# A change to a kernel

A Trainium2 kernel in Tile. Each change is traced through the code before it is run; then its result is given, and at the end why.

## The inputs

From the reference program:

~~~python
kernel_name = 'mk_adaln_d2_jaxref_r8_933ce2'
~~~

The reference program's inputs, by name, type and shape:

~~~text
L0_attn_hidden_states: float32 [1, 1024, 256]
L0_attn_q_a_w: float32 [192, 256]
L0_attn_q_a_ln_w: float32 [192]
L0_attn_q_b_w: float32 [3072, 192]
L0_attn_kv_a_w: float32 [1088, 256]
L0_attn_kv_a_ln_w: float32 [64]
L0_attn_kv_b_w: float32 [4096, 64]
L0_attn_o_w: float32 [256, 2048]
L0_attn_sp_q_w: float32 [256, 256]
L0_attn_sp_k_w: float32 [256, 256]
L0_attn_sp_v_w: float32 [256, 256]
L0_attn_sp_o_w: float32 [256, 256]
L0_attn_gate_w: float32 [2, 256]
L0_attn_gate_b: float32 [2]
L0_ffn_Wg: float32 [8, 256, 256]
L0_ffn_Wu: float32 [8, 256, 256]
L0_ffn_Wd: float32 [8, 256, 256]
L0_ffn_Wr: float32 [256, 8]
L0_ffn_temperature: float32 [1]
L0_c: float32 [1, 256]
L0_wmod: float32 [256, 1536]
L1_attn_Wq: float32 [256, 256]
L1_attn_bq: float32 [256]
L1_attn_Wk: float32 [256, 256]
L1_attn_bk: float32 [256]
L1_attn_Wv: float32 [256, 256]
L1_attn_bv: float32 [256]
L1_attn_Wo: float32 [256, 256]
L1_attn_bo: float32 [256]
L1_ffn_shared_w1: float32 [2, 256, 176]
L1_ffn_shared_b1: float32 [2, 176]
L1_ffn_shared_w2: float32 [2, 176, 256]
L1_ffn_shared_b2: float32 [2, 256]
L1_ffn_routed_w1: float32 [16, 256, 176]
L1_ffn_routed_b1: float32 [16, 176]
L1_ffn_routed_w2: float32 [16, 176, 256]
L1_ffn_routed_b2: float32 [16, 256]
L1_ffn_centroids: float32 [16, 256]
L1_ffn_bias: float32 [16]
L1_c: float32 [1, 256]
L1_wmod: float32 [256, 1536]
~~~

## The kernel

This version passes the check below.

~~~python
from contextlib import ExitStack
import concourse.bass as bass
import concourse.tile as tile
from concourse import mybir
from concourse.masks import make_causal_mask, make_identity
from concourse._compat import with_exitstack
F32 = mybir.dt.float32
BF16 = mybir.dt.bfloat16
AF = mybir.ActivationFunctionType
ALU = mybir.AluOpType
AX = mybir.AxisListType
P = 128
T = 1024
NT = T // P
HID = 256
NH = 16
DN, DR, DV = 128, 64, 128
QR, KVR = 192, 64
PW = 32
NG = NH * PW // P
LN_EPS, RMS_EPS = 1e-5, 1e-6
NE0 = 8
NE1, TOPK1 = 16, 4
FF1 = 176
ZONE_LO, ZONE_HI, ZONE_C = 0.5 - 0.2876820724517809, 0.5, 0.36787944117144233
MASKED = -1e30
@with_exitstack
def adaln_two_layers(ctx: ExitStack, tc: tile.TileContext, a: dict, out: bass.AP):
    nc = tc.nc
    pool = lambda name, bufs=1, **kw: tc.tile_pool(name=name, bufs=bufs, **kw)
    base = ctx.enter_context(pool("base"))
    small = ctx.enter_context(pool("small", 4))
    tmp = ctx.enter_context(pool("tmp", 2))
    psum = ctx.enter_context(pool("psum", 2, space=bass.MemoryType.PSUM))
    sc_tile = lambda: psum.tile([P, T], F32, tag="sc", name="sc")
    mm_tile = lambda: psum.tile([P, 512], F32, tag="mm", name="mm", bufs=4)
    turn = [0]
    def evacuate(dst, src):
        turn[0] ^= 1
        if turn[0]:
            nc.scalar.copy(dst, src)
        else:
            nc.vector.tensor_copy(dst, src)
    x = base.tile([P, NT, HID], F32, name="x")
    xv = a["x"].rearrange("o (t p) d -> p (o t) d", p=P)
    for i in range(2):
        nc.sync.dma_start(x[:, 4 * i : 4 * i + 4, :], xv[:, 4 * i : 4 * i + 4, :])
    cT = base.tile([P, 4], F32, name="cT")
    nc.sync.dma_start(cT[:, 0:2], a["c0"].rearrange("o (k p) -> p (o k)", p=P))
    nc.sync.dma_start(cT[:, 2:4], a["c1"].rearrange("o (k p) -> p (o k)", p=P))
    ident = base.tile([P, P], F32, name="ident")
    make_identity(nc, ident)
    ident16 = base.tile([P, P], BF16, name="ident16")
    nc.vector.tensor_copy(ident16, ident)
    cmask = base.tile([P, P], F32, name="cmask")
    make_causal_mask(nc, cmask, MASKED)
    mask_q = base.tile([P, P], BF16, name="mask_q")
    nc.vector.tensor_copy(mask_q, cmask)
    nc.gpsimd.memset(cmask, 0.0)
    nc.gpsimd.affine_select(
        out=cmask, in_=cmask, compare_op=ALU.is_ge, fill=MASKED, base=0,
        pattern=[[1, P]], channel_multiplier=-1,
    )
    mask_k = base.tile([P, P], BF16, name="mask_k")
    nc.vector.tensor_copy(mask_k, cmask)
    ranks_first = {}
    for n in (NE0, NE1):
        low = base.tile([P, n, n], F32, tag=f"low{n}", name=f"low{n}")
        nc.gpsimd.memset(low, 1.0)
        nc.gpsimd.affine_select(
            out=low, in_=low, compare_op=ALU.is_ge, fill=0.0, base=-1,
            pattern=[[1, n], [-1, n]], channel_multiplier=0,
        )
        ranks_first[n] = low
    cs = base.tile([P, 4], F32, name="cs")
    nc.scalar.activation(cs, cT, AF.Silu)
    one = base.tile([1, 1], F32, name="one")
    nc.vector.memset(one, 1.0)
    modT, gates_bc, by_token = {}, {}, {}
    def modulation(l, between=None):
        with pool(f"wmod{l}") as wmp:
            wm = wmp.tile([P, 2, 6 * HID], F32, name="wm")
            for i in range(3):
                cols = slice(i * 512, (i + 1) * 512)
                nc.sync.dma_start(wm[:, :, cols], a[f"wmod{l}"].rearrange("(k p) m -> p k m", p=P)[:, :, cols])
            if between is not None:
                between()
            crep = wmp.tile([P, 2, P], F32, name="crep")
            nc.vector.tensor_copy(crep, cs[:, 2 * l : 2 * l + 2].unsqueeze(2).to_broadcast([P, 2, P]))
            mrep = wmp.tile([P, 6 * HID], F32, name="mrep")
            yield
            for i in range(3):
                cols = slice(i * 512, (i + 1) * 512)
                ps = mm_tile()
                for k in range(2):
                    nc.tensor.matmul(ps, crep[:, k, :], wm[:, k, cols], start=(k == 0), stop=(k == 1))
                evacuate(mrep[:, cols], ps)
                yield
            pm = mm_tile()
            for i in (0, 1, 2, 3, 6, 7, 8, 9):
                nc.tensor.matmul(
                    pm[:, i : i + 1], mrep[0:1, i * P : (i + 1) * P], one, start=True, stop=True
                )
            mt = base.tile([P, 12], F32, tag=f"modT{l}", name=f"modT{l}")
            for i in (0, 6):
                nc.vector.tensor_copy(mt[:, i : i + 2], pm[:, i : i + 2])
                nc.vector.tensor_scalar_add(mt[:, i + 2 : i + 4], pm[:, i + 2 : i + 4], 1.0)
            modT[l] = mt
            if l == 1:
                by_token["shift"] = base.tile([P, HID], F32, name="shift_bc")
                nc.vector.tensor_copy(by_token["shift"], mrep[:, 3 * HID : 4 * HID])
                by_token["scale"] = base.tile([P, HID], F32, name="scale_bc")
                nc.vector.tensor_scalar_add(by_token["scale"], mrep[:, 4 * HID : 5 * HID], 1.0)
            g = mrep.rearrange("p (h c m) -> p h c m", h=2, c=3)[:, :, 2, :]
            gb = base.tile([P, 512], F32, tag=f"gbc{l}", name=f"gbc{l}")
            by = gb.rearrange("p (h m) -> p h m", h=2)
            nc.vector.tensor_scalar(by, g, 0.0, 2.0, ALU.is_ge, ALU.mult)
            nc.vector.tensor_scalar_add(gb, gb, -1.0)
            nc.vector.scalar_tensor_tensor(g, g, -1.0, g, ALU.mult, ALU.max)
            nc.vector.scalar_tensor_tensor(by, g, 0.25, by, ALU.max, ALU.mult)
            gates_bc[l] = gb
    hT = base.tile([P, 2, T], F32, name="hT")
    def layernorm(l, which, keep=None):
        mt = modT[l]
        s0 = 6 * which
        for i in range(2):
            st = small.tile([P, 4, 6], F32, name="st")
            mv = small.tile([P, 4, 2], F32, name="mv")
            for t in range(4):
                nc.vector.bn_stats(st[:, t, :], x[:, 4 * i + t, :])
                nc.vector.bn_aggr(mv[:, t, :], st[:, t, :])
            rs = small.tile([P, 4], F32, name="rs")
            nc.vector.tensor_scalar_add(rs, mv[:, :, 1], LN_EPS)
            sd = small.tile([P, 4], F32, name="sd")
            nc.scalar.activation(sd, rs, AF.Sqrt)
            rstd = small.tile([P, 4], F32, name="rstd")
            nc.vector.reciprocal(rstd, sd)
            pts = [mm_tile() for _ in range(2)]
            for t in range(4):
                tt = 4 * i + t
                n = tmp.tile([P, HID], F32, name="n") if keep is None else keep[:, tt, :]
                nc.vector.tensor_scalar(
                    n, x[:, tt, :], mv[:, t, 0:1], rstd[:, t : t + 1], ALU.subtract, ALU.mult
                )
                if keep is not None:
                    nc.vector.tensor_mul(n, n, by_token["scale"])
                    nc.vector.tensor_add(n, n, by_token["shift"])
                for k in range(2):
                    nc.tensor.transpose(pts[k][:, t * P : (t + 1) * P], n[:, k * P : (k + 1) * P], ident)
            for k in range(2):
                dst = hT[:, k, i * 512 : (i + 1) * 512]
                if keep is None:
                    nc.scalar.activation(
                        dst, pts[k], AF.Identity,
                        bias=mt[:, s0 + k : s0 + k + 1], scale=mt[:, s0 + 2 + k : s0 + 3 + k],
                    )
                else:
                    evacuate(dst, pts[k])
    def small_weights(wp, ws):
        wt = []
        for name, m in zip(ws, (512, 512, HID)):
            w = wp.tile([P, 2, m], F32, tag=name, name=name)
            nc.sync.dma_start(w, a[name].rearrange("(k p) m -> p k m", p=P))
            wt.append(w)
        return wt
    def small_projections(wt, qkv, put_q, put_k):
        qT = qkv.tile([P, NG, T], F32, name="qT")
        kT = qkv.tile([P, NG, T], F32, name="kT")
        v = qkv.tile([P, NT, NH, PW], F32, name="v")
        nc.gpsimd.memset(v[:, :, :, 16:], 0.0)
        nc.gpsimd.memset(v[:, :, :, 16:17], 1.0)
        ready = set()
        def parts():
            for g in range(NG):
                for dst, w, put in ((kT, wt[1], put_k), (qT, wt[0], put_q)):
                    for i in range(2):
                        ps = mm_tile()
                        for k in range(2):
                            nc.tensor.matmul(
                                ps, w[:, k, g * P : (g + 1) * P], hT[:, k, i * 512 : (i + 1) * 512],
                                start=(k == 0), stop=(k == 1),
                            )
                        put(dst, g, i, ps)
                        if (dst is qT) and i == 1:
                            ready.add(g)
                        yield
            for t in range(NT):
                ps = mm_tile()
                for k in range(2):
                    nc.tensor.matmul(
                        ps[:, :HID], hT[:, k, t * P : (t + 1) * P], wt[2][:, k, :], start=(k == 0), stop=(k == 1)
                    )
                evacuate(v[:, t, :, :16], ps[:, :HID].rearrange("p (h d) -> p h d", d=16))
                yield
        return (qT, kT, v), ready, parts()
    def small_attention(sp, qT, kT, v, causal, ready, fill):
        rows = [slice(PW * j, PW * (j + 1)) for j in range(4)]
        nmp = []
        for i in range(2):
            z = sp.tile([P, 4, 4, PW], F32, tag=f"nmp{i}", name="nmp", bufs=1)
            nc.gpsimd.memset(z, 0.0)
            nmp.append(z)
        units = [(half, g) for half in range(2) for g in range(NG)]
        state = {}
        def first_items(u):
            half, g = units[u]
            items = []
            for qi in range(4):
                qt = 4 * half + qi
                nk = (qt + 1) * P if causal else T
                for c0 in range(0, nk, 512):
                    items.append((qi, c0 // 512, min(nk, c0 + 512) - c0, causal and c0 + 512 >= nk))
            return items
        def first_pair(u, item, pair):
            half, g = units[u]
            qi, c, n, diag = item
            qt = 4 * half + qi
            if "mx" not in state.setdefault(u, {}):
                state[u]["mx"] = sp.tile([P, 4, 2, 4], F32, name="mx", bufs=6)
                if causal and half == 0:
                    nc.gpsimd.memset(state[u]["mx"][:, :, 1, :], MASKED)
            mx = state[u]["mx"]
            sc = sc_tile().rearrange("p (j k) -> p j k", j=2)
            for i in range(2):
                r = rows[2 * pair + i]
                nc.tensor.matmul(
                    sc[:, i, :n], qT[r, g, qt * P : (qt + 1) * P], kT[r, g, c * 512 : c * 512 + n],
                    start=True, stop=not diag,
                )
            yield
            for i in range(2 * diag):
                nc.tensor.matmul(sc[:, i, n - P : n], ident16, mask_q, start=False, stop=True)
            yield
            nc.vector.tensor_reduce(mx[:, qi, c, 2 * pair : 2 * pair + 2], sc[:, :, :n], AX.X, ALU.max)
        def put_maximum(u):
            half, g = units[u]
            z = nmp[u % 2]
            nc.vector.tensor_reduce(
                z[:, :, :, 17], state[u]["mx"].rearrange("p q c j -> p q j c"), AX.X, ALU.max, negate=True
            )
            ps = mm_tile()
            for qi in range(4):
                nc.tensor.transpose(
                    ps[:, qi * P : (qi + 1) * P], z[:, qi, :, :].rearrange("p j d -> p (j d)"), ident
                )
            q2 = sp.tile([P, 512], F32, name="q2", bufs=2)
            nc.vector.tensor_add(q2, qT[:, g, half * 512 : (half + 1) * 512], ps)
            state[u]["q2"] = q2
        def second_pair(u, kc, pair, pt, q0, wide):
            half, g = units[u]
            diag = causal and kc >= 4 * half
            if wide:
                sc = sc_tile().rearrange("p (j k) -> p j k", j=2)
                tiles = [sc[:, i, :] for i in range(2)]
            else:
                tiles = [mm_tile() for _ in range(2)]
            for i, ps in enumerate(tiles):
                r = rows[2 * pair + i]
                nc.tensor.matmul(
                    ps[:, q0:], kT[r, g, kc * P : (kc + 1) * P], state[u]["q2"][r, q0:],
                    start=True, stop=not diag,
                )
            yield
            for ps in tiles if diag else []:
                nc.tensor.matmul(ps[:, q0 : q0 + P], ident16, mask_k, start=False, stop=True)
            yield
            if wide:
                nc.scalar.activation(pt[:, 2 * pair : 2 * pair + 2, q0:], sc[:, :, q0:], AF.Exp)
                return
            for i, ps in enumerate(tiles):
                nc.scalar.activation(pt[:, 2 * pair + i, q0:], ps[:, q0:], AF.Exp)
        def together(*pairs):
            for _ in range(3):
                for it in pairs:
                    next(it, None)
        def over_v(four, p2):
            u, kc0 = steps[four[0]][:2]
            half, g = units[u]
            av = mm_tile()
            for n in four:
                _, kc, _, q0, _ = steps[n]
                pt = pts.pop(n)
                for j in range(4):
                    nc.tensor.matmul(
                        av[PW * j : PW * (j + 1), q0:], v[:, kc, 4 * g + j, :], pt[:, j, q0:],
                        start=(n == four[0]), stop=(n == four[-1]),
                    )
            if kc0 == 0:
                state[u]["cu"] = p2.tile([P, 512], F32, name="cu", bufs=2)
                nc.scalar.copy(state[u]["cu"], av)
            else:
                nc.vector.tensor_add(state[u]["cu"], state[u]["cu"], av)
            return u if steps[four[-1]][2] else None
        def divided(u, p2, nrm):
            half, g = units[u]
            ps = mm_tile()
            for qi in range(4):
                nc.tensor.transpose(ps[:, qi * P : (qi + 1) * P], state[u]["cu"][:, qi * P : (qi + 1) * P], ident)
            by = ps.rearrange("p (q j d) -> p q j d", q=4, d=PW)
            rs = p2.tile([P, 4, 4], F32, name="rs", bufs=2)
            nc.vector.reciprocal(rs, by[:, :, :, 16])
            nc.vector.tensor_mul(
                nrm[:, 4 * half : 4 * half + 4, 4 * g : 4 * g + 4, :],
                by[:, :, :, :16], rs.unsqueeze(3).to_broadcast([P, 4, 4, 16]),
            )
            del state[u]
        steps = []
        for u, (half, g) in enumerate(units):
            nkc = 4 * half + 4 if causal else NT
            for kc in range(nkc):
                steps.append((u, kc, kc == nkc - 1, max(0, kc - 4 * half) * P if causal else 0, nkc))
        pts = {}
        firsts = [(u, item) for u in range(len(units)) for item in first_items(u)]
        ahead = NT + 3
        for u, item in firsts[:ahead]:
            while units[u][1] not in ready:
                next(fill)
            together(first_pair(u, item, 0), first_pair(u, item, 1))
            for _ in range(4):
                next(fill, None)
            if u == 0 and item == first_items(0)[-1]:
                put_maximum(0)
        for _ in fill:
            pass
        p2, nrm = yield
        done = None
        for i in range(len(steps) + 2):
            if i < len(steps):
                u, kc, last, q0, nkc = steps[i]
                pts[i] = p2.tile([P, 4, 512], F32, name="pt", bufs=7)
                now = firsts[i + ahead : i + ahead + 1]
                second = lambda pair: second_pair(u, kc, pair, pts[i], q0, not now)
                if now:
                    for pair in range(2):
                        together(first_pair(*now[0], pair), second(1 - pair))
                else:
                    together(second(0), second(1))
            if i % 4 == 1:
                if i > 4:
                    ended = over_v(range(i - 5, i - 1), p2)
                    if done is not None:
                        divided(done, p2, nrm)
                    done = ended
                if i < len(steps) and kc == nkc - 3 and u + 1 < len(units):
                    put_maximum(u + 1)
        divided(done, p2, nrm)
        yield
    def small_output(sp, nrm, wo, put, bv=None, bo=None):
        cT = sp.tile([P, 4, 512], F32, tag="pt", name="pt", bufs=7).rearrange("p (k i) m -> p k (i m)", k=2)
        for i in range(2):
            for k in range(2):
                ps = mm_tile()
                for q in range(4):
                    nc.tensor.transpose(
                        ps[:, q * P : (q + 1) * P],
                        nrm[:, 4 * i + q, 8 * k : 8 * k + 8, :].rearrange("p h d -> p (h d)"), ident,
                    )
                dst = cT[:, k, i * 512 : (i + 1) * 512]
                if bv is None:
                    evacuate(dst, ps)
                else:
                    nc.scalar.activation(dst, ps, AF.Identity, bias=bv[:, k : k + 1])
        for t in range(NT):
            ps = mm_tile()
            for k in range(2):
                nc.tensor.matmul(
                    ps[:, :HID], cT[:, k, t * P : (t + 1) * P], wo[:, k, :],
                    start=(k == 0), stop=(k == 1 and bo is None),
                )
            if bo is not None:
                nc.tensor.matmul(ps[:, :HID], bo[0], bo[1], start=False, stop=True)
            put(t, ps[:, :HID])
    acc = base.tile([P, NT, HID], F32, name="acc")
    with pool("l0a") as l0, pool("mla") as ml:
        lnw = l0.tile([P, 2], F32, name="lnw")
        gate_b = l0.tile([P, 2], F32, name="gate_b")
        q0T = l0.tile([P, T], F32, name="q0T")
        mixT = l0.tile([P, T], F32, name="mixT")
        gsm = l0.tile([P, NT, 2], F32, name="gsm")
        cos = ml.tile([P, T], F32, name="cos")
        sin = ml.tile([P, T], F32, name="sin")
        scale = (DN + DR) ** -0.5
        wq0 = ml.tile([P, NH, KVR], F32, name="wq0")
        wq1 = ml.tile([P, NH, KVR], F32, name="wq1")
        nc.gpsimd.memset(wq1[64:128], 0.0)
        wvo = ml.tile([P, NH // 2, HID], F32, name="wvo")
        kv32 = ml.tile([P, 4 * NT, KVR], F32, name="kv32")
        def low_rank(lr, wA):
            lg = lr.tile([P, NT, 2], F32, name="lg")
            qa = lr.tile([P, NT, QR + KVR], F32, name="qa")
            sq = lr.tile([P, NT, 2], F32, name="sq")
            junk = lr.tile([P, QR], F32, name="junk")
            for t in range(NT):
                ps = mm_tile()
                for k in range(2):
                    nc.tensor.matmul(
                        ps[:, : QR + KVR + 2], hT[:, k, t * P : (t + 1) * P], wA[:, k, :],
                        start=(k == 0), stop=(k == 1),
                    )
                nc.vector.tensor_copy(qa[:, t, :], ps[:, : QR + KVR])
                nc.vector.tensor_add(lg[:, t, :], ps[:, QR + KVR : QR + KVR + 2], gate_b)
                nc.scalar.activation(junk, qa[:, t, :QR], AF.Square, accum_out=sq[:, t, 0:1])
                nc.scalar.activation(junk[:, :KVR], qa[:, t, QR:], AF.Square, accum_out=sq[:, t, 1:2])
            nc.vector.tensor_scalar(sq[:, :, 0], sq[:, :, 0], 1.0 / QR, RMS_EPS, ALU.mult, ALU.add)
            nc.vector.tensor_scalar(sq[:, :, 1], sq[:, :, 1], 1.0 / KVR, RMS_EPS, ALU.mult, ALU.add)
            sd = lr.tile([P, NT, 2], F32, name="sdq")
            nc.scalar.activation(sd, sq, AF.Sqrt)
            rn = lr.tile([P, NT, 2], F32, name="rn")
            nc.vector.reciprocal(rn, sd)
            yield
            for i in range(2):
                pts = [mm_tile() for _ in range(2)]
                for j in range(4):
                    t = 4 * i + j
                    nc.vector.tensor_scalar_mul(qa[:, t, :QR], qa[:, t, :QR], rn[:, t, 0:1])
                    nc.vector.tensor_scalar_mul(qa[:, t, QR:], qa[:, t, QR:], rn[:, t, 1:2])
                    for k in range(2):
                        nc.tensor.transpose(
                            pts[k][:, j * P : (j + 1) * P], qa[:, t, k * P : (k + 1) * P], ident
                        )
                for k, dst in enumerate((q0T, mixT)):
                    nc.scalar.activation(
                        dst[:, i * 512 : (i + 1) * 512], pts[k], AF.Copy, scale=lnw[:, k : k + 1]
                    )
                yield
            gm = lr.tile([P, NT], F32, name="gm")
            nc.vector.tensor_reduce(gm, lg, AX.X, ALU.max)
            nc.vector.tensor_sub(lg, lg, gm.unsqueeze(2).to_broadcast([P, NT, 2]))
            nc.scalar.activation(gsm, lg, AF.Exp)
            gs = lr.tile([P, NT], F32, name="gs")
            nc.vector.tensor_reduce(gs, gsm, AX.X, ALU.add)
            nc.vector.reciprocal(gs, gs)
            nc.vector.tensor_mul(gsm, gsm, gs.unsqueeze(2).to_broadcast([P, NT, 2]))
        def latents_by_token(ab):
            kvt = ab.tile([P, NT, KVR], F32, name="kvt")
            ps = mm_tile()
            for t in range(NT):
                nc.tensor.transpose(
                    ps[:, t * KVR : (t + 1) * KVR], mixT[64:128, t * P : (t + 1) * P], ident[64:128, 64:128]
                )
            evacuate(kvt, ps.rearrange("p (t m) -> p t m", t=NT))
            by = kv32.rearrange("p (t b) m -> p t b m", b=4)
            for r in range(4):
                for b in range(4):
                    nc.sync.dma_start(by[32 * r : 32 * r + 32, :, b, :], kvt[32 * b : 32 * b + 32])
            yield
        def fold_weights(qn, wkv, wo):
            for m, n in ((slice(0, P), P), (slice(P, QR), 64)):
                for b in range(2):
                    ps = mm_tile()[0:n, :]
                    for i in range(8):
                        h = 8 * b + (i ^ 1)
                        nc.tensor.matmul(
                            ps[:, 64 * i : 64 * i + 64], qn[:, h, m], wkv[:, 0, h, :], start=True, stop=True
                        )
                        if i == 3:
                            yield
                    by = ps.rearrange("p (h m) -> p h m", h=8)
                    if n == P:
                        nc.scalar.mul(wq0[:, 8 * b : 8 * b + 8, :], by, scale)
                    else:
                        nc.scalar.mul(wq1[0:64, 8 * b : 8 * b + 8, :], by, scale)
                    yield
            for b in range(4):
                ps = mm_tile()
                for i in range(2):
                    for j in range(2):
                        h = 4 * b + 2 * i + j
                        nc.tensor.matmul(
                            ps[64 * j : 64 * j + 64, i * HID : (i + 1) * HID],
                            wkv[:, 1, h, :], wo[:, h, :], start=True, stop=True,
                        )
                nc.scalar.copy(wvo[:, 2 * b : 2 * b + 2, :], ps.rearrange("p (i m) -> p i m", i=2))
                yield
        with pool("pat") as pat:
            sp_o = pat.tile([P, 2, HID], F32, name="sp_o")
            kone = pat.tile([P, 1], F32, name="kone")
            def put_q(dst, g, i, ps):
                nc.scalar.mul(dst[:, g, i * 512 : (i + 1) * 512], ps, 0.25)
            def put_k(dst, g, i, ps):
                nc.scalar.activation(dst[:, g, i * 512 : (i + 1) * 512], ps, AF.Identity, bias=kone)
            with pool("absorb") as ab:
                qn = ab.tile([P, NH, QR], F32, name="qn")
                wkv = ab.tile([P, 2, NH, KVR], F32, name="wkv")
                wo = ab.tile([P, NH, HID], F32, name="wo")
                wA = ab.tile([P, 2, QR + KVR + 2], F32, name="wA")
                wt = []
                def loads():
                    nc.sync.dma_start(wA, a["wA"].rearrange("(k p) m -> p k m", p=P))
                    nc.sync.dma_start(lnw, a["lnw"].rearrange("(k p) -> p k", p=P))
                    nc.sync.dma_start(gate_b, a["gate_b"].partition_broadcast(P))
                    nc.sync.dma_start(kone, a["k_one"].rearrange("(p o) -> p o", o=1))
                    wt.extend(small_weights(ab, ("sp_q", "sp_k", "sp_v")))
                    nc.sync.dma_start(qn, a["q_nope"].rearrange("h p m -> p h m"))
                    for i in range(2):
                        nc.sync.dma_start(
                            wkv[:, i], a["kv_b"][:, i * P : (i + 1) * P, :].rearrange("h p m -> p h m")
                        )
                    nc.sync.dma_start(wo, a["o"].rearrange("(h p) m -> p h m", p=P))
                    nc.sync.dma_start(sp_o, a["sp_o"].rearrange("(k p) m -> p k m", p=P))
                    nc.sync.dma_start(cos, a["cos"])
                    nc.sync.dma_start(sin, a["sin"])
                for _ in modulation(0, loads):
                    pass
                layernorm(0, 0)
                with tc.manual_schedule(engines={mybir.EngineType.PE}):
                    qkv, ready, parts = small_projections(wt, pat, put_q, put_k)
                    with pool("lowrank") as lr:
                        low = low_rank(lr, wA)
                        next(low)
                        while 0 not in ready:
                            next(parts)
                        for _ in low:
                            pass
                    def fill():
                        yield from parts
                        yield from latents_by_token(ab)
                        yield from fold_weights(qn, wkv, wo)
                        yield from modulation(1)
                    att = small_attention(pat, *qkv, False, ready, fill())
                    next(att)
            with pool("pat2") as pat2:
                nrm = pat2.tile([P, NT, NH, 16], F32, name="nrm")
                with tc.manual_schedule(engines={mybir.EngineType.PE}):
                    att.send((pat2, nrm))
                small_output(
                    pat2, nrm, sp_o,
                    lambda t, ps: nc.vector.tensor_scalar_mul(acc[:, t, :], ps, gsm[:, t, 1:2]),
                )
        with pool("mla1") as m1, pool("mla2", 2) as m2:
            kf = [[m1.tile([P, T], F32, tag=f"kf{i}{j}", name="kf") for j in range(2)] for i in range(2)]
            for i in range(2):
                nc.gpsimd.tensor_copy(kf[i][0][64:128, :], mixT[64:128, :])
                nc.scalar.copy(kf[i][1][0:64, :], mixT[64:128, :])
            wts, qfs, prs, sums, pts, cxs, bcs, rws, avs = {}, {}, {}, {}, {}, {}, {}, {}, {}
            def turned(dst, at, ps, i, mul):
                cols = slice(i * 512, (i + 1) * 512)
                sw = m2.tile([P, 512], F32, name="sw")
                for s in range(4):
                    src, to = slice(32 * s, 32 * s + 32), slice(32 * (s ^ 1), 32 * (s ^ 1) + 32)
                    nc.scalar.mul(sw[to, :], ps[src, :], mul)
                t1 = m2.tile([P, 512], F32, name="t1")
                nc.vector.scalar_tensor_tensor(t1, ps, mul, cos[:, cols], ALU.mult, ALU.mult)
                nc.gpsimd.tensor_mul(sw, sw, sin[:, cols])
                for j in range(2):
                    pe = slice(64 * j, 64 * j + 64)
                    nc.gpsimd.tensor_add(dst[j][pe, at], t1[pe, :], sw[pe, :])
            def weights_of(p):
                wk = m2.tile([P, 2, P], F32, name="wk")
                nc.sync.dma_start(wk, a["k_pe"][:, p * P : (p + 1) * P].rearrange("(k p) m -> p k m", p=P))
                wpe = m2.tile([P, 2, P], F32, name="wpe")
                nc.sync.dma_start(wpe, a["q_pe"][:, p * P : (p + 1) * P].rearrange("(k p) m -> p k m", p=P))
                wts[p] = (wk, wpe)
            def key_part(p, i):
                cols = slice(i * 512, (i + 1) * 512)
                ps = mm_tile()
                for k in range(2):
                    nc.tensor.matmul(ps, wts[p][0][:, k, :], hT[:, k, cols], start=(k == 0), stop=(k == 1))
                turned(kf[p % 2], cols, ps, i, 1.0)
            def query_part(p, i, turn):
                cols = slice(i * 512, (i + 1) * 512)
                ps = mm_tile()
                if turn:
                    qfs[p, i] = [m2.tile([P, 512], F32, tag=f"qf{j}", name="qf", bufs=3) for j in range(2)]
                    w0, w1 = wts[p][1][:, 0, :], wts[p][1][:, 1, :]
                else:
                    w0 = wq0[:, 2 * p : 2 * p + 2, :].rearrange("p h m -> p (h m)")
                    w1 = wq1[:, 2 * p : 2 * p + 2, :].rearrange("p h m -> p (h m)")
                nc.tensor.matmul(ps, w0, q0T[:, cols], start=True, stop=False)
                nc.tensor.matmul(ps, w1, mixT[:, cols], start=False, stop=True)
                if turn:
                    turned(qfs[p, i], slice(0, 512), ps, i, scale)
                else:
                    nc.scalar.copy(qfs[p, i][1][0:64, :], ps[0:64, :])
                    nc.scalar.copy(qfs[p, i][0][64:128, :], ps[64:128, :])
            units = [(p, i) for p in range(NH // 2) for i in range(2)]
            def scores(n):
                u, t, j = n // 8, n % 8 // 2, n % 2
                p, i = units[u]
                if n % 8 == 0:
                    sums[u] = m2.tile([P, 4, 2], F32, name="ssum", bufs=3)
                sc = sc_tile()
                for k in range(2):
                    c = slice(k * 512, (k + 1) * 512)
                    nc.tensor.matmul(
                        sc[:, c], qfs[p, i][j][:, t * P : (t + 1) * P], kf[p % 2][j][:, c], start=True, stop=True
                    )
                nmax = small.tile([P, 1], F32, name="nmax")
                nc.vector.tensor_reduce(nmax, sc, AX.X, ALU.max, negate=True)
                pr = m2.tile([P, T], F32, name="pr", bufs=3)
                nc.scalar.activation(pr, sc, AF.Exp, bias=nmax, accum_out=sums[u][:, t, j : j + 1])
                prs[n] = pr
            def transposed(n):
                u, t, j = n // 8, n % 8 // 2, n % 2
                if n % 8 == 0:
                    pts[u] = [m2.tile([P, T // 32, P], F32, tag=f"pt{k}", name="pt") for k in range(2)]
                nc.vector.transpose(
                    pts[u][j][:, :, 32 * t : 32 * t + 32], prs.pop(n).rearrange("p (b k) -> p b k", k=32)
                )
            def one_over_sums(u):
                rsum = m2.tile([P, 4, 2], F32, name="rsum")
                nc.vector.reciprocal(rsum, sums.pop(u))
                rws[u] = m1.tile([P, 4, 2, 64], F32, name="rw")
                nc.gpsimd.tensor_copy(rws[u], rsum.unsqueeze(3).to_broadcast([P, 4, 2, 64]))
            def by_latent(u):
                rw = rws.pop(u)
                ps = mm_tile()
                for t in range(4):
                    nc.tensor.transpose(
                        ps[:, t * P : (t + 1) * P], rw[:, t, :, :].rearrange("p j m -> p (j m)"), ident
                    )
                bcs[u] = m1.tile([P, 4, P], F32, name="bc")
                nc.scalar.copy(bcs[u], ps.rearrange("p (t q) -> p t q", t=4))
            def over_latents(u, part):
                n = T // 32 // 4
                if part == 0:
                    avs[u] = [mm_tile() for _ in range(4)]
                pt, av = pts[u], avs[u]
                for b in range(n * part, n * part + n):
                    for r in range(4):
                        row = slice(32 * r, 32 * r + 32)
                        for j in range(2):
                            nc.tensor.matmul(
                                av[r][64 * j : 64 * j + 64, :P], kv32[row, b, :], pt[j][row, b, :],
                                start=(b == 0), stop=(b == 4 * n - 1),
                            )
                if part < 3:
                    return
                del pts[u], avs[u]
                cxs[u] = m2.tile([P, 4, P], F32, name="cx")
                bc = bcs.pop(u)
                for r in range(4):
                    q = slice(32 * r, 32 * r + 32)
                    nc.vector.tensor_mul(
                        cxs[u][:, :, q], av[r][:, :P].rearrange("p (t q) -> p t q", t=4), bc[:, :, q]
                    )
            def out_part(u, t):
                p, i = units[u]
                ps = mm_tile()
                nc.tensor.matmul(ps[:, :HID], cxs[u][:, t, :], wvo[:, p, :], start=True, stop=True)
                nc.vector.scalar_tensor_tensor(
                    acc[:, 4 * i + t, :], ps[:, :HID], gsm[:, 4 * i + t, 0:1], acc[:, 4 * i + t, :],
                    ALU.mult, ALU.add,
                )
            beside = {}
            def at(n, fn, *args):
                beside.setdefault(n, []).append((fn, args))
            for u, (p, i) in enumerate(units):
                n = 8 * u
                at(n + 8, by_latent, u)
                for part in range(4):
                    at(n + 9 + part, over_latents, u, part)
                for t, m in enumerate((14, 15, 16, 16)):
                    at(n + m, out_part, u, t)
                if i == 0:
                    if p + 1 < NH // 2:
                        at(n, weights_of, p + 1)
                if p + 1 < NH // 2:
                    at(n + 5, query_part, p + 1, i, True)
                    at(n + 6, query_part, p + 1, i, False)
                    at(n + (7 if i == 0 else 0), key_part, p + 1, i)
            with tc.manual_schedule(engines={mybir.EngineType.PE}):
                weights_of(0)
                key_part(0, 0)
                query_part(0, 0, True)
                key_part(0, 1)
                query_part(0, 0, False)
                scores(0)
                scores(1)
                query_part(0, 1, True)
                query_part(0, 1, False)
                for n in range(8 * len(units)):
                    if n % 8 == 0 and n:
                        one_over_sums(n // 8 - 1)
                    if n + 2 < 8 * len(units):
                        scores(n + 2)
                    transposed(n)
                    for fn, args in beside.pop(n, []):
                        fn(*args)
                one_over_sums(len(units) - 1)
                for n in sorted(beside):
                    for fn, args in beside[n]:
                        fn(*args)
    def residual(gate):
        for t in range(NT):
            nc.vector.tensor_mul(acc[:, t, :], acc[:, t, :], gate)
            nc.vector.tensor_add(x[:, t, :], x[:, t, :], acc[:, t, :])
    residual(gates_bc[0][:, :HID])
    def by_expert(ap, n):
        return ap.unsqueeze(2).to_broadcast([P, NT, n])
    def top_mask(rt, s, n, k):
        sj = s.unsqueeze(2).to_broadcast([P, NT, n, n])
        se = s.unsqueeze(3).to_broadcast([P, NT, n, n])
        gt = rt.tile([P, NT, n, n], F32, name="gt")
        eq = rt.tile([P, NT, n, n], F32, name="eq")
        nc.vector.tensor_tensor(gt, sj, se, ALU.is_gt)
        nc.vector.tensor_tensor(eq, sj, se, ALU.is_equal)
        nc.vector.tensor_mul(eq, eq, ranks_first[n].unsqueeze(1).to_broadcast([P, NT, n, n]))
        nc.vector.tensor_add(gt, gt, eq)
        mask = rt.tile([P, NT, n], F32, name="mask")
        nc.vector.tensor_reduce(mask, gt, AX.X, ALU.add)
        nc.vector.tensor_scalar(mask, mask, float(k) - 0.5, None, ALU.is_lt)
        return mask
    def normalize(rt, w, n):
        s = rt.tile([P, NT], F32, name="wsum_n")
        nc.vector.tensor_reduce(s, w, AX.X, ALU.add)
        nc.vector.tensor_scalar_max(s, s, 1e-8)
        nc.vector.reciprocal(s, s)
        nc.vector.tensor_mul(w, w, by_expert(s, n))
    def router_sigmoid(rt, w, n, neg):
        ps = mm_tile()
        for t in range(NT):
            for k in range(2):
                nc.tensor.matmul(
                    ps[:, t * n : (t + 1) * n], hT[:, k, t * P : (t + 1) * P], w[:, k, :],
                    start=(k == 0), stop=(k == 1),
                )
        sg = rt.tile([P, NT, n], F32, name="sigm")
        flat = sg.rearrange("p t e -> p (t e)")
        nc.vector.tensor_scalar(flat, ps[:, : NT * n], neg, 87.0, ALU.mult, ALU.min)
        nc.scalar.activation(flat, flat, AF.Exp)
        nc.vector.tensor_scalar_add(flat, flat, 1.0)
        nc.vector.reciprocal(flat, flat)
        return sg
    layernorm(0, 1)
    with pool("l0f") as rt, pool("l0f2", 2) as f2, pool("ew", 3) as ew:
        wr = rt.tile([P, 2, NE0], F32, name="wr")
        nc.sync.dma_start(wr, a["wr"].rearrange("(k p) e -> p k e", p=P))
        tmpr = rt.tile([P, 1], F32, name="tmpr")
        nc.sync.dma_start(tmpr, a["temperature"].partition_broadcast(P))
        nc.vector.reciprocal(tmpr, tmpr)
        shape = [P, NT, NE0]
        nc.vector.tensor_scalar_mul(tmpr, tmpr, -1.0)
        inh = router_sigmoid(rt, wr, NE0, tmpr)
        zone = rt.tile(shape, F32, name="zone")
        nc.vector.tensor_scalar(zone, inh, ZONE_LO, None, ALU.is_ge)
        nc.vector.scalar_tensor_tensor(zone, inh, ZONE_HI, zone, ALU.is_le, ALU.mult)
        dist = rt.tile(shape, F32, name="dist")
        nc.vector.tensor_scalar_add(dist, inh, -ZONE_C)
        nc.vector.scalar_tensor_tensor(dist, dist, -1.0, dist, ALU.mult, ALU.max)
        wts = rt.tile(shape, F32, name="wts")
        nc.scalar.activation(wts, dist, AF.Exp, scale=-1.0 / 0.1)
        fb = rt.tile(shape, F32, name="fb")
        nc.scalar.activation(fb, dist, AF.Exp, scale=-1.0 / 0.3)
        nc.vector.tensor_mul(wts, wts, zone)
        none = rt.tile([P, NT], F32, name="none")
        nc.vector.tensor_reduce(none, wts, AX.X, ALU.add)
        nc.vector.tensor_scalar(none, none, 1e-8, None, ALU.is_lt)
        some = rt.tile([P, NT], F32, name="some")
        nc.vector.tensor_scalar(some, none, -1.0, 1.0, ALU.mult, ALU.add)
        mask = top_mask(rt, fb, NE0, 2)
        nc.vector.tensor_mul(fb, fb, mask)
        normalize(rt, fb, NE0)
        nc.vector.tensor_mul(wts, wts, by_expert(some, NE0))
        nc.vector.tensor_mul(fb, fb, by_expert(none, NE0))
        nc.vector.tensor_add(wts, wts, fb)
        normalize(rt, wts, NE0)
        for e in range(NE0):
            w = ew.tile([P, 3, 2, HID], F32, tag="ew", name="w")
            for i, name in enumerate(("wg", "wu", "wd")):
                nc.sync.dma_start(w[:, i], a[name][e].rearrange("(k p) f -> p k f", p=P))
            he = f2.tile([P, 2, T], F32, name="he")
            for f in range(2):
                for i in range(2):
                    cols = slice(i * 512, (i + 1) * 512)
                    gu = sc_tile()
                    for s in range(2):
                        for k in range(2):
                            nc.tensor.matmul(
                                gu[:, s * 512 : (s + 1) * 512], w[:, s, k, f * P : (f + 1) * P], hT[:, k, cols],
                                start=(k == 0), stop=(k == 1),
                            )
                    sg = f2.tile([P, 512], F32, name="sg", bufs=3)
                    nc.scalar.activation(sg, gu[:, :512], AF.Silu)
                    nc.vector.tensor_mul(he[:, f, cols], gu[:, 512:], sg)
            for t in range(NT):
                ps = mm_tile()
                for f in range(2):
                    nc.tensor.matmul(
                        ps[:, :HID], he[:, f, t * P : (t + 1) * P], w[:, 2, f, :],
                        start=(f == 0), stop=(f == 1),
                    )
                if e == 0:
                    nc.vector.tensor_scalar_mul(acc[:, t, :], ps[:, :HID], wts[:, t, 0:1])
                else:
                    nc.vector.scalar_tensor_tensor(
                        acc[:, t, :], ps[:, :HID], wts[:, t, e : e + 1], acc[:, t, :], ALU.mult, ALU.add
                    )
    residual(gates_bc[0][:, HID:])
    layernorm(1, 0)
    with pool("l1a") as l1:
        bias = l1.tile([P, 2, NG], F32, name="bias")
        nc.sync.dma_start(bias, a["l1_bias"].rearrange("b (g p) -> p b g", p=P))
        bv = l1.tile([P, 2], F32, name="bv")
        nc.sync.dma_start(bv, a["l1_bv"].rearrange("(k p) -> p k", p=P))
        bo = l1.tile([1, HID], F32, name="bo")
        nc.sync.dma_start(bo, a["l1_bo"].rearrange("(o m) -> o m", o=1))
        ones = l1.tile([1, P], F32, name="ones")
        nc.vector.memset(ones, 1.0)
        alibi = a["alibi"].rearrange("(g j) t -> j g t", j=4)
        def put_q(dst, g, i, ps):
            nc.vector.tensor_scalar(
                dst[:, g, i * 512 : (i + 1) * 512], ps, bias[:, 0, g : g + 1], 0.25, ALU.add, ALU.mult
            )
        def put_k(dst, g, i, ps):
            nc.scalar.activation(
                dst[:, g, i * 512 : (i + 1) * 512], ps, AF.Identity, bias=bias[:, 1, g : g + 1]
            )
            if i == 1:
                for j in range(4):
                    nc.sync.dma_start(dst[PW * j + 16 : PW * j + 17, g, :], alibi[j : j + 1, g, :])
        wt = small_weights(l1, ("l1_q", "l1_k", "l1_v"))
        wo = l1.tile([P, 2, HID], F32, name="wo")
        nc.sync.dma_start(wo, a["l1_o"].rearrange("(k p) m -> p k m", p=P))
        nrm = l1.tile([P, NT, NH, 16], F32, name="nrm")
        with tc.manual_schedule(engines={mybir.EngineType.PE}):
            qkv, ready, parts = small_projections(wt, l1, put_q, put_k)
            att = small_attention(l1, *qkv, True, ready, parts)
            next(att)
            att.send((l1, nrm))
        def put(t, ps):
            at = tmp.tile([P, HID], F32, name="at")
            nc.vector.tensor_mul(at, ps, gates_bc[1][:, :HID])
            nc.vector.tensor_add(x[:, t, :], x[:, t, :], at)
        small_output(l1, nrm, wo, put, bv, (ones, bo))
    layernorm(1, 1, keep=acc)
    with pool("l1f") as rt, pool("l1f2", 2) as f2, pool("ew1", 3) as ew, pool(
        "dram", space=bass.MemoryType.DRAM
    ) as dram:
        wr = rt.tile([P, 2, NE1], F32, name="wr")
        nc.sync.dma_start(wr, a["centroids"].rearrange("(k p) e -> p k e", p=P))
        rb = rt.tile([P, NE1], F32, name="rb")
        nc.sync.dma_start(rb, a["route_bias"].partition_broadcast(P))
        b1 = rt.tile([P, 9, 3], F32, name="b1")
        nc.sync.dma_start(b1, a["moe_b1"].rearrange("n c p -> p n c"))
        shape = [P, NT, NE1]
        gat = router_sigmoid(rt, wr, NE1, -1.0)
        nc.vector.tensor_add(gat, gat, rb.unsqueeze(1).to_broadcast(shape))
        mask = top_mask(rt, gat, NE1, TOPK1)
        nc.vector.tensor_mul(gat, gat, mask)
        normalize(rt, gat, NE1)
        gT = rt.tile([NE1, T], F32, name="gT")
        for i in range(2):
            ps = mm_tile()
            for t in range(4):
                nc.tensor.transpose(ps[:NE1, t * P : (t + 1) * P], gat[:, 4 * i + t, :], ident)
            evacuate(gT[:, i * 512 : (i + 1) * 512], ps[:NE1, :])
        gD = dram.tile([NE1, T], F32, name="gD")
        nc.sync.dma_start(gD, gT)
        def gates_of(n):
            g = f2.tile([P, 3, T], F32, name="gate")
            for s in range(2):
                row = gD[2 * n + s, :]
                nc.sync.dma_start(g[:, s, :], row.partition_broadcast(P))
                nc.sync.dma_start(g[64 * s : 64 * s + 64, 2, :], row.partition_broadcast(64))
            return g
        sums = [mm_tile() for _ in range(4)]
        for n in range(9):
            w = ew.tile([P, 3 * 2 * HID], F32, tag="ew", name="w")
            w1 = w[:, :768].rearrange("p (k m) -> p k m", k=2)
            w2 = w[:, 768:].rearrange("p (c m) -> p c m", c=3)
            nc.sync.dma_start(w1, a["moe_w1"][n].rearrange("(k p) m -> p k m", p=P))
            nc.sync.dma_start(w2, a["moe_w2"][n].rearrange("(c p) m -> p c m", p=P))
            g = gates_of(n - 1) if n else None
            he = f2.tile([P, 3, T], F32, name="he1")
            for c in range(3):
                ps = sc_tile()
                for k in range(2):
                    for i in range(2):
                        nc.tensor.matmul(
                            ps[:, i * 512 : (i + 1) * 512], w1[:, k, c * P : (c + 1) * P],
                            hT[:, k, i * 512 : (i + 1) * 512], start=(k == 0), stop=(k == 1),
                        )
                nc.scalar.activation(he[:, c, :], ps, AF.Relu, bias=b1[:, n, c : c + 1])
                if n:
                    nc.vector.tensor_mul(he[:, c, :], he[:, c, :], g[:, c, :])
            for c in range(3):
                for t in range(NT):
                    nc.tensor.matmul(
                        sums[t // 2][:, t % 2 * HID : (t % 2 + 1) * HID],
                        he[:, c, t * P : (t + 1) * P], w2[:, c, :],
                        start=(n == 0 and c == 0 and t % 2 == 0), stop=(n == 8 and c == 2 and t % 2 == 1),
                    )
        ov = out.rearrange("o (t p) d -> p (o t) d", p=P)
        for t in range(NT):
            nc.vector.tensor_add(acc[:, t, :], acc[:, t, :], sums[t // 2][:, t % 2 * HID : (t % 2 + 1) * HID])
            nc.vector.tensor_mul(acc[:, t, :], acc[:, t, :], gates_bc[1][:, HID:])
            nc.vector.tensor_add(x[:, t, :], x[:, t, :], acc[:, t, :])
            if t % 2:
                nc.sync.dma_start(ov[:, t - 1 : t + 1, :], x[:, t - 1 : t + 1, :])
def _tables(np):
    f = np.float32
    inv = (f(1.0) / f(10000.0) ** (np.arange(0, DR, 2, dtype=f) / f(DR))).astype(f)
    ang = np.outer(np.arange(T, dtype=f), inv).astype(f)
    cos, sin = np.cos(ang).astype(f).T, np.sin(ang).astype(f).T
    start = 2.0 ** -(2.0 ** -(np.log2(NH) - 3))
    slopes = np.array([start * start**i for i in range(NH)], f)
    alibi = slopes[:, None] * (np.arange(T, dtype=f) - f(T - 1))[None, :]
    return np.tile(cos, (4, 1)), np.concatenate([-sin, sin, -sin, sin]), alibi.astype(f)
def _laid_out(np, d):
    c = np.ascontiguousarray
    def heads(w):
        w = w.reshape(w.shape[0], NH, 16)
        return c(np.concatenate([w, np.zeros_like(w)], 2).reshape(w.shape[0], NH * PW))
    def head_vector(b, behind=0.0, last=0.0):
        o = np.zeros((NH, PW), np.float32)
        o[:, :16] = b.reshape(NH, 16)
        o[:, 16] = behind
        o[:, 17] = last
        return o.reshape(NH * PW)
    kv_a = d["L0_attn_kv_a_w"]
    q_b = d["L0_attn_q_b_w"].reshape(NH, DN + DR, QR)
    w1 = np.concatenate([d["L1_ffn_shared_w1"], d["L1_ffn_routed_w1"]])
    b1 = np.concatenate([d["L1_ffn_shared_b1"], d["L1_ffn_routed_b1"]])
    w2 = np.concatenate([d["L1_ffn_shared_w2"], d["L1_ffn_routed_w2"]])
    b2 = np.concatenate([d["L1_ffn_shared_b2"], d["L1_ffn_routed_b2"]])
    mw1 = np.zeros((9, HID, 3 * P), np.float32)
    mb1 = np.zeros((9, 3, P), np.float32)
    mw2 = np.zeros((9, 3 * P, HID), np.float32)
    n = FF1 - P
    for s in range(2):
        at = 2 * P + 64 * s
        mw1[:, :, s * P : (s + 1) * P] = w1[s::2, :, :P]
        mw1[:, :, at : at + n] = w1[s::2, :, P:]
        mb1[:, s] = b1[s::2, :P]
        mb1[:, 2, 64 * s : 64 * s + n] = b1[s::2, P:]
        mb1[:, 2, 64 * s + n] = 1.0
        mw2[:, s * P : (s + 1) * P] = w2[s::2, :P]
        mw2[:, at : at + n] = w2[s::2, P:]
        mw2[:, at + n] = b2[s::2]
    cos, sin, alibi = _tables(np)
    return {
        "x": d["L0_attn_hidden_states"],
        "c0": d["L0_c"],
        "c1": d["L1_c"],
        "wmod0": d["L0_wmod"],
        "wmod1": d["L1_wmod"],
        "wA": c(np.concatenate([d["L0_attn_q_a_w"], kv_a[:KVR], d["L0_attn_gate_w"]]).T),
        "lnw": np.concatenate([d["L0_attn_q_a_ln_w"], d["L0_attn_kv_a_ln_w"]]),
        "gate_b": d["L0_attn_gate_b"],
        "sp_q": heads(d["L0_attn_sp_q_w"].T),
        "sp_k": heads(d["L0_attn_sp_k_w"].T),
        "sp_v": c(d["L0_attn_sp_v_w"].T),
        "sp_o": c(d["L0_attn_sp_o_w"].T),
        "k_one": head_vector(np.zeros(HID, np.float32), last=1.0)[:P],
        "q_nope": c(q_b[:, :DN]),
        "q_pe": c(np.concatenate([q_b[:, DN:].reshape(NH * DR, QR).T, np.zeros((2 * P - QR, NH * DR), np.float32)])),
        "kv_b": d["L0_attn_kv_b_w"].reshape(NH, DN + DV, KVR),
        "k_pe": c(kv_a[KVR:].T),
        "o": c(d["L0_attn_o_w"].T),
        "cos": c(cos),
        "sin": c(sin),
        "wg": d["L0_ffn_Wg"],
        "wu": d["L0_ffn_Wu"],
        "wd": d["L0_ffn_Wd"],
        "wr": d["L0_ffn_Wr"],
        "temperature": d["L0_ffn_temperature"],
        "l1_q": heads(d["L1_attn_Wq"]),
        "l1_k": heads(d["L1_attn_Wk"]),
        "l1_v": d["L1_attn_Wv"],
        "l1_o": d["L1_attn_Wo"],
        "l1_bias": np.stack([
            head_vector(d["L1_attn_bq"], behind=4.0), head_vector(d["L1_attn_bk"], last=1.0),
        ]),
        "l1_bv": d["L1_attn_bv"],
        "l1_bo": d["L1_attn_bo"],
        "alibi": alibi,
        "moe_w1": mw1,
        "moe_b1": mb1,
        "moe_w2": mw2,
        "centroids": c(d["L1_ffn_centroids"].T),
        "route_bias": d["L1_ffn_bias"],
    }
def kernel(**inputs):
    import numpy as np
    import concourse.bacc as bacc
    from concourse.bass_utils import run_bass_kernel_spmd as run
    nc = bacc.Bacc("TRN2", target_bir_lowering=False, num_devices=1)
    laid = _laid_out(np, {k: np.asarray(v) for k, v in inputs.items()})
    arrays, aps = {}, {}
    for name, v in laid.items():
        v = np.ascontiguousarray(v)
        arrays[f"in_{name}_dram"] = v
        aps[name] = nc.dram_tensor(
            f"in_{name}_dram", v.shape, mybir.dt.from_np(v.dtype), kind="ExternalInput"
        ).ap()
    out = nc.dram_tensor("out_0_dram", (1, T, HID), F32, kind="ExternalOutput").ap()
    with tile.TileContext(nc) as tc:
        adaln_two_layers(tc, aps, out)
    r = run(nc, [arrays], core_ids=[0])
    return r.results[0]["out_0_dram"]
~~~

## The check

Each version is built for the chip and then run in the instruction-level simulator with its race detector on. The run must end, and the outputs must be finite and agree with the reference within bounds. A version can fail by a data race, a semaphore race, a deadlock, NaN or inf, wrong values, a read of memory that it has not written, or a refusal by the build. The simulator fills memory that was never written with NaN and refuses most reads of bytes that still belong to an earlier tile. Tile gives a tile its slot at its first write; tiles of one tag take their slots in the order in which the code first writes them, while other ready work may be reordered; a deadlock over slots is found when the kernel is built.

## Change 1, to the kernel above

~~~diff
--- before.py
+++ after.py
@@ -210,6 +210,8 @@
                 nk = (qt + 1) * P if causal else T
                 for c0 in range(0, nk, 512):
                     items.append((qi, c0 // 512, min(nk, c0 + 512) - c0, causal and c0 + 512 >= nk))
+            if causal:
+                items.sort(key=lambda it: (it[2] == 512, it[3] and it[2] == 512, -it[2]))
             return items
         def first_pair(u, item, pair):
             half, g = units[u]
@@ -228,9 +230,7 @@
                     start=True, stop=not diag,
                 )
             yield
-            for i in range(2 * diag):
-                nc.tensor.matmul(sc[:, i, n - P : n], ident16, mask_q, start=False, stop=True)
-            yield
+            yield [(sc[:, i, n - P : n], mask_q) for i in range(2 * diag)]
             nc.vector.tensor_reduce(mx[:, qi, c, 2 * pair : 2 * pair + 2], sc[:, :, :n], AX.X, ALU.max)
         def put_maximum(u):
             half, g = units[u]
@@ -261,18 +261,22 @@
                     start=True, stop=not diag,
                 )
             yield
-            for ps in tiles if diag else []:
-                nc.tensor.matmul(ps[:, q0 : q0 + P], ident16, mask_k, start=False, stop=True)
-            yield
+            yield [(ps[:, q0 : q0 + P], mask_k) for ps in (tiles if diag else [])]
             if wide:
                 nc.scalar.activation(pt[:, 2 * pair : 2 * pair + 2, q0:], sc[:, :, q0:], AF.Exp)
                 return
             for i, ps in enumerate(tiles):
                 nc.scalar.activation(pt[:, 2 * pair + i, q0:], ps[:, q0:], AF.Exp)
         def together(*pairs):
-            for _ in range(3):
-                for it in pairs:
-                    next(it, None)
+            for it in pairs:
+                next(it)
+            masks = [m for it in pairs for m in next(it)]
+            for s in range(4 if masks else 0):
+                for b, (dst, mask) in enumerate(masks):
+                    r = rows[(b + s) % 4]
+                    nc.tensor.matmul(dst, ident16[r, :], mask[r, :], start=False, stop=(s == 3))
+            for it in pairs:
+                next(it, None)
         def over_v(four, p2):
             u, kc0 = steps[four[0]][:2]
             half, g = units[u]
~~~

### Trace

1. The diff, in order.
 - `items.sort(...)` reorders the causal items of each unit.
 - `first_pair` no longer issues its mask matmuls. It yields `(sc[:, i, n - P : n], mask_q)` pairs.
 - `second_pair` likewise yields `(ps[:, q0 : q0 + P], mask_k)`.
 - `together` collects the pairs and issues four K=32 matmuls per bank, using rows `rows[(b + s) % 4]` of `ident16` and the mask. No tag, pool or shape changes.

2. Does the sort break anything that relies on item order? For half 0 the items become n = 384, 256, 128, 512, all diagonal. For half 1 they become 384, 256, 128 diagonal, then four 512 non-diagonal, then 512 diagonal. The set and the counts are unchanged (4 and 8). Every `mx[:, qi, c, ...]` is still written, and half 0 still gets c=1 from `memset(..., MASKED)`. `item == first_items(0)[-1]` matches the fourth item, after the other three, so `put_maximum(0)` has its inputs. Later, `put_maximum(u + 1)` depends on how many items were issued, which the sort leaves alone. This closes.

3. Does the generator protocol hold? The first `next(it)` issues the scores and returns None. The second returns a list, empty when not diagonal, and the third runs the reduce or Exp. `range(2 * diag)` is 0 or 2. Layer 0 has `masks` empty, so `range(0)` issues nothing. Slot order is unchanged because score tiles are still first written in the same sequence, and no new wait over slots arises.

4. Are values and operands right? `ident16[r, :]` is [32, 128] bf16 and `mask[r, :]` is [32, 128] bf16, both starting at 0, 32, 64 or 96. Each product places 32 mask rows on their own output partitions and adds zero elsewhere. Over s = 0..3, `(b + s) % 4` visits every row group once, so the sum is the full mask. The scores used `start=True` over all the columns touched, so the has_written bits are set and the four matmuls accumulate. The reduce and Exp are traced after s = 3. Values close.

5. The row tile is the new matter. Formerly a bank got one K=32 score matmul and then a K=128 mask that occupies all four row groups. Now one bank gets matmuls from four different row tiles. The Trainium skill's PSUM page states that different row tiles cannot access one PSUM bank at the same time, that the ISA does not restrict this, and that software must synchronize them; measured, it raises a collision or gives wrong sums. Tile gives two TensorE instructions queue order only, and its notes except exactly this case from bank safety.

6. First trip: u = 0, item n=384, both first pairs. The score banks b0..b3 use rows 0..3. Masks at s=0 use rows 0..3 on b0..b3, the same row tile as each score. At s=1, b0 uses row 1. Could it meet the s=0 write of b0 by row 0? Row group 1 was last used by b1's mask, issued after b0's. The TensorE page measures matmuls as monotone in start and end, so once row 1 is free, b0's earlier matmul has ended too. With four masks the rotation itself supplies an order.

7. Which pairs share a step later? `ahead` is 11, so step i takes `firsts[i + 11]`.
 - Step 0: N=512 with n=512 diagonal. Steps 1 to 3: 384/384, 256/256, 128/128. All have four masks.
 - Steps 5 to 7: the u=4 items 384, 256, 128 meet kc 1..3. Four masks.
 - Steps 8 to 11: u=2, kc 0..3, all diagonal with N = 512, 384, 256, 128, meet `firsts[19..22]`, the four 512 non-diagonal items of u=4. Only two masks.
 - Steps 12 to 15 pair diagonals again. Steps 16 to 19 have no diagonal on either side. Steps 20 to 23 have both. From 37 on, only wide second pairs remain, with four masks.

8. Four masks with pair = 1: first_pair uses rows 2, 3 (b0, b1), and second(0) rows 0, 1 (b2, b3). Mask b0 takes row 0, last used by b2's score, which was issued after b0's score. It starts only when that has ended. Mask b2 takes row 2 and starts after mask b0, hence after b2's score. The chain holds here by issue and row occupancy.

9. Step 8, pair = 0: `together(first_pair(*now[0], 0), second(1))`. Score issue is row 0 into F0, row 1 into F1, row 2 into S0, row 3 into S1. The mask list is only S0, S1, so b = 0 is S0 and its s=0 matmul uses row 0. Is it held behind S0's score on row 2? The last user of row group 0 is F0's score, issued before S0's. Nothing with row 2 lies between, and no semaphore exists between TensorE instructions. F0 and S0 are both 512 wide, started a few nanoseconds apart, so row 0 frees slightly before row 2 has finished writing S0. The mask may then write S0's bank from row tile 0 while row tile 2 still writes it. The same holds for S1: row 1 against row 3.

10. Steps 9 to 11 have the same missing chain; there F0's 512 columns outlast S0's 384, 256 or 128, so only relative length separates them, not an ordering. With pair = 1 in these steps, masks S0, S1 take rows 0, 1, matching their scores, and the later shifts follow shared rows.

11. Does the group's data dependency order them? The overlapping columns are 0:128 of S0, which the score writes early. The bank as a whole is the conflict unit, so disjoint addresses in time do not help. Queue order is start order, and different row tiles run concurrently.

12. Weighing: values, masks, sort and slots close. The riskiest access is the row-0 mask write into the bank that row 2's score is writing at step 8, with nothing ordering the two. More broadly, every new mask group relies on row rotation in place of synchronization. A conflict of row tiles in one PSUM bank is the likely first report; a pass remains possible if queue order on TensorE is accepted as enough.

Verdict before the run: it fails with a data race (chance of passing: 37 in 100).

### Result

The version failed with a data race.

~~~text
PsumBankConflict: PSUM bank conflict (core 0): PE WRITE(sc_9549) and the earlier PE WRITE(sc_9549) both use PSUM bank 4, partitions 0-31, and nothing orders them: the earlier instruction is PE instruction #5938 and engine PE is only synchronized with PE instructions through #5930. PSUM collision: two Tensor Engine matmuls from different row tiles (stationary operands at SBUF partitions 0 and 32, tiling mode 32x128) write the same PSUM bank quadrant (partitions 0-127 and 0-127) without ordering. The PE array runs different row tiles of one tiling mode concurrently; on trn2 this is NRT error 1004 (PSUM_COLLISION) at 4 or more fp32 columns per matmul and silently wrong sums at 1-2 columns.
Prior Instruction I-9555 :  PE Matmult out=[dt.float32@sc_9549_set+256:[[1024, 128], [1, 128]]] in=[dt.bfloat16@mask_q_85_set:[[128, 32], [1, 128]], dt.bfloat16@ident16_78_set:[[128, 32], [1, 128]]] start_tensor_calc=False stop_tensor_calc=False tile_size=(32, 128) tile_position=(0, 0) ldweights=False 
Current Instruction I-9559 :  PE Matmult out=[dt.float32@sc_9549_set+256:[[1024, 128], [1, 128]]] in=[dt.bfloat16@mask_q_85_set+4096:[[128, 32], [1, 128]], dt.bfloat16@ident16_78_set+4096:[[128, 32], [1, 128]]] start_tensor_calc=False stop_tensor_calc=False tile_size=(32, 128) tile_position=(32, 0) ldweights=False 
~~~

## Trying a fix

Step 5 names the rule, but the report hits the place step 6 let through. Both writes go to `sc_9549` at offset 256, so `n` is 384 and `i` 0. Prior I-9555 is `s` = 0 from partition 0; current I-9559, four masks later, is `s` = 1 from partition 32 (offset 4096 is 32 rows of 128). The prior write is PE #5938, while PE is synchronized only through #5930: row rotation supplies no order. `r = rows[(b + s) % 4]` set it off, for `mask_q` and `mask_k` alike. Every bank must keep its score's row tile through all four masks, so all 32-row blocks must be readable at every row group. Identity and masks depend only on column minus row, so 224-column bands supply the blocks; undoing the K=32 split would discard the change.

~~~diff
--- before.py
+++ after.py
@@ -51,10 +51,15 @@
     ident = base.tile([P, P], F32, name="ident")
     make_identity(nc, ident)
-    ident16 = base.tile([P, P], BF16, name="ident16")
-    nc.vector.tensor_copy(ident16, ident)
+    def banded(src, name):
+        band = base.tile([P, P + 3 * PW], BF16, tag=name, name=name)
+        for j in range(4):
+            r = slice(PW * j, PW * (j + 1))
+            nc.scalar.copy(band[r, :P], src[3 * PW : P, :])
+            nc.scalar.copy(band[r, P:], src[0:PW, PW:])
+        return band
+    ident16 = banded(ident, "ident16")
     cmask = base.tile([P, P], F32, name="cmask")
     make_causal_mask(nc, cmask, MASKED)
-    mask_q = base.tile([P, P], BF16, name="mask_q")
-    nc.vector.tensor_copy(mask_q, cmask)
+    mask_q = banded(cmask, "mask_q")
     nc.gpsimd.memset(cmask, 0.0)
     nc.gpsimd.affine_select(
@@ -62,6 +67,5 @@
         pattern=[[1, P]], channel_multiplier=-1,
     )
-    mask_k = base.tile([P, P], BF16, name="mask_k")
-    nc.vector.tensor_copy(mask_k, cmask)
+    mask_k = banded(cmask, "mask_k")
     ranks_first = {}
     for n in (NE0, NE1):
@@ -231,5 +235,5 @@
                 )
             yield
-            yield [(sc[:, i, n - P : n], mask_q) for i in range(2 * diag)]
+            yield [(sc[:, i, n - P : n], mask_q, rows[2 * pair + i]) for i in range(2 * diag)]
             nc.vector.tensor_reduce(mx[:, qi, c, 2 * pair : 2 * pair + 2], sc[:, :, :n], AX.X, ALU.max)
         def put_maximum(u):
@@ -262,5 +266,8 @@
                 )
             yield
-            yield [(ps[:, q0 : q0 + P], mask_k) for ps in (tiles if diag else [])]
+            yield [
+                (ps[:, q0 : q0 + P], mask_k, rows[2 * pair + i])
+                for i, ps in enumerate(tiles if diag else [])
+            ]
             if wide:
                 nc.scalar.activation(pt[:, 2 * pair : 2 * pair + 2, q0:], sc[:, :, q0:], AF.Exp)
@@ -273,7 +280,7 @@
             masks = [m for it in pairs for m in next(it)]
             for s in range(4 if masks else 0):
-                for b, (dst, mask) in enumerate(masks):
-                    r = rows[(b + s) % 4]
-                    nc.tensor.matmul(dst, ident16[r, :], mask[r, :], start=False, stop=(s == 3))
+                block = slice((3 - s) * PW, (3 - s) * PW + P)
+                for dst, mask, r in masks:
+                    nc.tensor.matmul(dst, ident16[r, block], mask[r, block], start=False, stop=(s == 3))
             for it in pairs:
                 next(it, None)
~~~

Each score and its four masks now share one row tile, so queue order suffices inside a bank, while the four banks still use different row tiles. Window `(3 - s) * PW` yields source rows `32 * s` onward, so the sum stays the full mask. The bands add 192 bytes each, 576 per partition, and SBUF is nearly full in `pat2`. Cross-quadrant copies have a model in `turned`. The remaining risks are space and the contents `make_causal_mask` is assumed to write. Chance of passing: 88 in 100.

The patched version passed the check.

The pass confirms that keeping a bank's writes in one row tile cures the fault, and that the bands fit and hold the right values; the patched version was not run on a chip. That the mask depends "only on column minus row" rests on `make_causal_mask`, which is not printed. "Every bank must keep" is too strong: real ordering between row tiles would also do. Given up is the rotation of a bank's masks over four row groups.

## Why change 1 failed

The rule is on the PSUM page of the Trainium skill and in the message: two matmuls from different row tiles may not write one PSUM bank at once, and software must order them. Before the change, the mask matmul used all 128 rows, so it added no second 32-row tile.

Error 1004 is given for 4 or more columns; these have 128. Harm on a chip is therefore possible, but this spacing was not run there.

The trace in hindsight. The forecast was right, and step 5 decided it with the row-tile rule. The reported pair, however, is the one step 6 dismissed.

Step 6 is false: "the rotation itself supplies an order". The message says nothing orders the s=0 and s=1 writes of b0. Step 8's "The chain holds here" rests on the same unsupported claim; the TensorE page says one matmul's drain overlaps the next one's fill.

Step 7 is false: "only wide second pairs remain, with four masks". Steps 40 to 43 (u=7, kc 0..3) have none; 37 to 39 and 44 to 47 have four.

Step 10's "later shifts follow shared rows" is false too: with pair = 1, S1's mask at s=1 takes row 2, last used by F0's score, which was issued before S1's own writes. The two-mask case of steps 9 and 10 is not what was reported. The result settles that queue order is not accepted across different row tiles of one tiling mode that write the same PSUM bank quadrant; the patched version's pass shows that it is accepted within one row tile.

To carry over. When matmuls of one tiling mode use fewer than 128 rows, as after a K=128 matmul is split into K=32 pieces, check that all of them that write the same PSUM bank quadrant use the same row tile, or that something beyond queue order orders the writes from different row tiles; rotating row groups is no ordering.
